# A change to a kernel

A Trainium2 kernel in raw Bass. Each change is traced through the code before it is run; then its result is given, and at the end why.

## The inputs

From the reference program:

~~~python
kernel_name = 'mk_adj_resnorm_d4_adj_256_a24c0c'
~~~

The reference program's inputs, by name, type and shape:

~~~text
x: float32 [4096, 256]
adj: int32 [4096, 4096]
L0_gnn_W: float32 [4, 256, 64]
L0_gnn_a: float32 [4, 128, 1]
L1_gnn_W: float32 [256, 256]
L1_gnn_a1: float32 [64]
L1_gnn_a2: float32 [64]
L2_gnn_W: float32 [256, 256]
L2_gnn_a_src: float32 [256, 1]
L2_gnn_a_dst: float32 [256, 1]
L2_gnn_W_bcdt: float32 [256, 384]
L2_gnn_b_bcdt: float32 [384]
L2_gnn_abp_w: float32 [128, 256]
L2_gnn_abp_b: float32 [256]
L2_gnn_cp_w: float32 [128, 1]
L2_gnn_cp_b: float32 [1]
L2_gnn_W_hz: float32 [256, 1024]
L2_gnn_b_hz: float32 [1024]
L2_gnn_out_w: float32 [512, 256]
L2_gnn_out_b: float32 [256]
L2_gnn_fe1_w: float32 [256, 512]
L2_gnn_fe1_b: float32 [512]
L2_gnn_fe_ln_g: float32 [512]
L2_gnn_fe_ln_b: float32 [512]
L2_gnn_fe2_w: float32 [512, 256]
L2_gnn_fe2_b: float32 [256]
L2_gnn_A: float32 [128]
L2_gnn_D: float32 [1]
L2_gnn_g1_w: float32 [512, 512]
L2_gnn_g1_b: float32 [512]
L2_gnn_g_ln_g: float32 [512]
L2_gnn_g_ln_b: float32 [512]
L2_gnn_g2_w: float32 [512, 256]
L2_gnn_g2_b: float32 [256]
L2_gnn_ln_g: float32 [256]
L2_gnn_ln_b: float32 [256]
L3_gnn_W: float32 [256, 256]
L3_gnn_b: float32 [256]
L3_gnn_a: float32 [256, 1]
~~~

## The kernel

This version passes the check below. Parts that the changes do not touch are left out, as marked.

~~~python
from contextlib import ExitStack
import concourse.bass as bass
from concourse import mybir
ds = bass.ds
ALU = mybir.AluOpType
ACT = mybir.ActivationFunctionType
AX = mybir.AxisListType
RMAX = bass.bass_isa.ReduceOp.max
F32 = mybir.dt.float32
BF16 = mybir.dt.bfloat16
FP8 = mybir.dt.float8e4
U8 = mybir.dt.uint8
U32 = mybir.dt.uint32
I32 = mybir.dt.int32
P = 128
N = 4096
F = 256
T = N // P
QT = 4
QUADS = T // QT
H = 4
D = F // H
C = D + 1
PARTS = 3
KW = PARTS * C
GT = 4
GI = GT * P
NG = N // GI
BITS = 8
Q = T // BITS
WORDS = GI // 4
ONE = 0x40404040
BIG = 2.0 ** 60
SLOPES = (0.01, 0.2, 0.2)
EPS = 1e-5
CHUNK = 8
FIRST_CHUNKS = T // CHUNK
POOL_CHUNKS = {0: 3, 1: 3, 2: 3, 3: 1}
UNITS = NG * BITS
PACKED_FIRST = QUADS
PACKING = (T - PACKED_FIRST) // GT
DI = 512
SD = 128
ET = 2
EI = ET * P
EG = T // ET
CREDIT = 2
NORM_LINKS = {1: 4, 2: 2, 3: 1, 4: 2}
def values_before(l):
    return sum(POOL_CHUNKS[m] + (H - 1) * NG for m in range(l))
class Chain:
    def __init__(self, sem):
        self.sem, self.start, self.local, self.base = sem, 0, 0, 0
    def enter(self, i, per):
        self.base, self.per, self.local = self.start + i * per, per, 0
    def settle(self):
        self.start += self.local
        self.base, self.local = self.start, 0
    def leave(self, trips):
        assert self.local == self.per, (self.local, self.per)
        self.start += trips * self.per
        self.base, self.local = self.start, 0
    def next(self):
        self.local += 1
        return self.base + self.local
def gnn_kernel(nc, A, out, last_layer=3):
    with ExitStack() as ctx:
        def sb(name, shape, dt=F32):
            return ctx.enter_context(nc.sbuf_tensor(name, shape, dt))
        def sem(name):
            return ctx.enter_context(nc.semaphore(name))
# ... lines 72 to 94 left out
        sums = sb("sums", [P, 2, GT, 2, C])
# ... lines 96 to 119 left out
            def __init__(self, view):
                self.view, self.at = view, 0
            def take(self, *shape):
                n = 1
                for d in shape:
                    n *= d
                piece = self.view[:, self.at:self.at + n]
                self.at += n
                assert self.at <= self.view.shape[1]
                names = "abc"[:len(shape)]
                if len(shape) == 1:
                    return piece
                return piece.rearrange(f"p ({' '.join(names)}) -> p {' '.join(names)}", **dict(zip(names, shape)))
# ... lines 133 to 161 left out
        attn_dram = nc.dram_tensor("attn_dram", [N, F], F32)[:, :]
        bank = [ctx.enter_context(nc.psum_tensor(f"bank{i}", [P, 512], F32)) for i in range(8)]
        src_dram = [nc.dram_tensor(f"src_dram{l}", [H * T, P], F32)[:, :] for l in range(3)]
# ... lines 165 to 200 left out
        s_sums = sem("sums_made")
# ... lines 202 to 213 left out
        E.out_ps, E.hs2, E.parts = sem("e_out_in_psum"), sem("e_hs2_made"), sem("e_parts_made")
        def wide_count(i, old):
            return i * (2 * ET) - (ET if old else 0)
        def T_count(i, n):
            return i * (3 * ET) - (2 - n) * ET
        E.wide_ps, E.var, E.rstd, E.norm = (sem(n) for n in ("e_wide_in_psum", "e_wide_var", "e_wide_rstd",
                                                             "e_wide_normed"))
# ... lines 221 to 227 left out
        SUMS = NG * H + 1
        @block.sync
        def _(sp):
            def load_vector(dst, src):
                sp.dma_start(dst, src.partition_broadcast(P)).then_inc(s_w, 16)
            def load_weights(l):
# ... lines 234 to 248 left out
                elif l == 2:
                    load_vector(avec[:, 0, :], A["L2_gnn_a_src"][:, 0])
                    load_vector(avec[:, 1, :], A["L2_gnn_a_dst"][:, 0])
                else:
                    load_vector(avec[:, 0, :], A["L3_gnn_a"][:, 0])
                    load_vector(bvec[:, :], A["L3_gnn_b"])
            def load_adj(t):
                for half in range(2):
                    sp.wait_ge(s_adjbf, t * 2 + (half - 1))
                    sp.dma_start(adj_in[:, half, :], A["adj"][ds(t * P, P), half * 2048:(half + 1) * 2048])\
                        .then_inc(s_adj[half], 16)
            def score_rows(l):
                sp.wait_ge(s_src, l + 1)
                sp.dma_start(src_dram[l], srcT[:, :]).then_inc(s_srcst, 16)
                sp.wait_ge(s_srcst, 16 * (l + 1))
                flat = src_dram[l].rearrange("a b -> (a b)")
                def load(slot, grp):
                    sp.dma_start(srow[:, slot, :], flat[ds(grp * GI, GI)].partition_broadcast(P))\
                        .then_inc(s_srow[slot], 16)
                def load_next(gg, slot):
                    sp.wait_ge(s_above, (gg * 2 + (l * H * NG + slot - 1)) * BITS)
                    load(slot, gg * 2 + slot)
                first = 0
                if l == 0:
                    load(0, 0)
                    load(1, 1)
                    with sp.Fori(0, PACKING // 2) as gg:
                        for slot in range(2):
                            for i in range(GT):
                                load_adj(gg * (2 * GT) + (PACKED_FIRST + slot * GT + i))
                            load_next(gg + 1, slot)
                    first = 1 + PACKING // 2
                with sp.Fori(first, H * NG // 2) as gg:
                    for slot in range(2):
                        load_next(gg, slot)
            def dense2():
                def store(begin, end):
                    sp.dma_start(attn_dram[:, begin:end].rearrange("(t p) f -> p t f", p=P),
                                 attn2[:, :, begin:end]).then_inc(E.stored, 16)
                def load(*matrices):
                    for name, m in matrices:
                        sp.dma_start(m, A[f"L2_gnn_{name}"].rearrange("(k p) f -> p k f", p=P))\
                            .then_inc(E.weights, 16)
# ... lines 292 to 307 left out
                for name, r in row.items():
                    src = A[f"L2_gnn_{name}"]
                    src = src[:, 0] if name == "cp_w" else src
                    sp.dma_start(r, src.partition_broadcast(P)).then_inc(E.rows, 16)
                def load_attention(g):
                    sp.dma_start(hatt, attn_dram[ds(g * EI, EI), :].rearrange("(t p) f -> p t f", p=P))\
                        .then_inc(E.hatt, 16)
                load_attention(0)
                with sp.Fori(1, EG) as g:
                    sp.wait_ge(E.T_ps, g * (3 * ET) - 2 * ET + ET)
                    sp.wait_ge(E.parts, g)
                    load_attention(g)
            sp.dma_start(x[:, :, :], A["x"].rearrange("(t p) f -> p t f", p=P)).then_inc(s_x, 16)
            load_weights(0)
            for half in range(2):
                sp.dma_start(adj_in[:, half, :], A["adj"][0:P, half * 2048:(half + 1) * 2048])\
                    .then_inc(s_adj[half], 16)
            with sp.Fori(1, PACKED_FIRST) as t:
                load_adj(t)
            for l in range(4):
# ... lines 328 to 341 left out
        loaded_weights = [16 * 10, 16 * 19, 16 * 22, 16 * 25]
        def value_parts(eng, chain, vtmp, kind, j0, n, p, slot):
            big, rest = vtmp[:, 0, 0:n, :], vtmp[:, 1, 0:n, :]
            e = emul[:, kind, ds(p, 1), ds(j0, n)].rearrange("p a n -> p n a")
            part = [values[:, slot, ds(j0, n), kind * KW + i * C:kind * KW + (i + 1) * C] for i in range(PARTS)]
            eng.tensor_copy(big[:, :, D:C], e)
            eng.tensor_tensor(big[:, :, 0:D], h[:, ds(j0, n), ds(p * D, D)],
# ... lines 349 to 359 left out
            eng.nop(nofuse=True)
            return eng.tensor_tensor(part[2], rest, part[1], ALU.subtract)
        VALUE_LINKS = 4
        @block.gpsimd
        def _(pool):
            chain = Chain(s_pool)
            pool.memset(exponents[:, 1:1 + GT], -1.0)
            for i, signal in enumerate((s_quot, s_quot)):
                pool.memset(credits[:, i:i + 1], 0.0).then_inc(signal, 1)
# ... lines 369 to 375 left out
            for k in range(BITS):
                last = pool.tensor_scalar(powers[:, k, :], ident[:, :], float(2 ** k), None, ALU.mult)
            last.then_inc(s_const, 1)
            chain.settle()
            def make_rstd(l, q):
                pool.wait_ge(s_var, q + ((l - 1) * QUADS + 1))
                pool.nop(nofuse=True)
                pool.tensor_scalar(lnst[:, :, 8:9], lnst[:, :, 7:8], EPS, None, ALU.add).then_inc(s_pool, 1)
                pool.wait_ge(s_pool, chain.next())
                pool.tensor_tensor(lnst[:, :, 9:10], lnst[:, :, 8:9],
                                   minus_half.unsqueeze(2).to_broadcast([P, QT, 1]), ALU.pow)\
                    .then_inc(s_rstd, 1)
            def rstd_of_quads(l):
                with pool.Fori(0, QUADS) as q:
                    chain.enter(q, 1)
                    make_rstd(l, q)
                chain.leave(QUADS)
            def stage_x():
                pool.wait_ge(s_x, 16)
                with pool.Fori(0, QUADS) as q:
                    pool.wait_ge(s_xtps, q * 2 + 1)
                    pool.nop(nofuse=True)
                    pool.tensor_copy(xs, x[:, ds(q * QT, QT), :]).then_inc(s_xmade, QT)
            def global_max(l):
                n = H if l < 3 else 1
                pool.wait_ge(s_pmax, l + 1)
                pool.partition_all_reduce(smax[:, 1, 0:n], smax[:, 0, 0:n], P, RMAX).then_inc(s_max, 1)
            def first_values(l):
                if l < 3:
                    pool.wait_ge(s_exps, l + 1)
                else:
                    pool.wait_ge(s_emul, 1)
                with pool.Fori(0, POOL_CHUNKS[l]) as c:
                    chain.enter(c, VALUE_LINKS)
                    value_parts(pool, chain, vtmp_pool, 0, c * CHUNK, CHUNK, 0, 0).then_inc(s_vals, 1)
                chain.leave(POOL_CHUNKS[l])
            def quotient(l, p, g, par):
                target = attn2 if l == 2 else h
                pool.wait_ge(s_sums, p * NG + g + (l * SUMS + 3))
                pool.nop(nofuse=True)
                dst = target[:, ds(g * GT, GT), ds(p * D, D)]
                if l < 3:
                    c = [cmul[:, s, ds(p, 1), ds(g * GT, GT)].rearrange("p a n -> p n a")
                         .to_broadcast([P, GT, C]) for s in range(2)]
                    pool.tensor_tensor(quot[:, 0], sums[:, par, :, 0, :], c[0], ALU.mult)
                    pool.tensor_tensor(quot[:, 1], sums[:, par, :, 1, :], c[1], ALU.mult)\
                        .then_inc(s_pool, 1)
                    pool.wait_ge(s_pool, chain.next())
# ... lines 424 to 431 left out
                    pool.nop(nofuse=True)
                else:
                    total, inverse = sums[:, par, :, 0, :], quot[:, 1, :, 0:1]
                    pool.tensor_scalar(quot[:, 0, :, 0:1], total[:, :, D:C],
                                       2e-38, None, ALU.max).then_inc(s_pool, 1)
                    pool.wait_ge(s_pool, chain.next())
                    pool.nop(nofuse=True)
# ... lines 439 to 442 left out
                done = pool.tensor_tensor(dst, total[:, :, 0:D],
                                          inverse.to_broadcast([P, GT, D]), ALU.mult)
                done.then_inc(s_quot, 1)
            def attention(l):
                kinds = 2 if l < 3 else 1
                per_group = VALUE_LINKS * kinds + (3 if l < 3 else 2)
                for p in range(H if l < 3 else H - 1):
                    links = per_group - (0 if p < H - 1 else VALUE_LINKS * kinds)
                    if p < H - 1:
                        pool.wait_ge(s_unit, p * UNITS + (CREDIT + l * H * UNITS))
                    with pool.Fori(0, NG // 2) as gg:
                        for par in range(2):
                            g = gg * 2 + par
                            chain.enter(g, links)
                            if p < H - 1:
                                for kind in range(kinds):
                                    made = value_parts(pool, chain, vtmp_pool, kind, g * GT, GT, p + 1, 1 - p % 2)
                                made.then_inc(s_vals, 1)
                            quotient(l, p, g, par)
                    chain.leave(NG)
                if l < 3:
                    return
                quotient(3, H - 1, 0, 0)
                quotient(3, H - 1, 1, 1)
                make_rstd(4, 0)
                chain.settle()
                with pool.Fori(1, NG // 2) as gg:
                    chain.enter(gg - 1, 2 * (2 + 1))
                    for par in range(2):
                        quotient(3, H - 1, gg * 2 + par, par)
                        make_rstd(4, gg * 2 + (par - 1))
                chain.leave(NG // 2 - 1)
                make_rstd(4, QUADS - 1)
                chain.settle()
            def rstd(stats, waits, at, signal):
                pool.wait_ge(waits, at)
                pool.nop(nofuse=True)
                pool.tensor_scalar(stats[:, 8:9], stats[:, 7:8], EPS, None, ALU.add).then_inc(s_pool, 1)
                pool.wait_ge(s_pool, chain.next())
                pool.nop(nofuse=True)
                pool.tensor_tensor(stats[:, 9:10], stats[:, 8:9], minus_half, ALU.pow).then_inc(signal, 1)
            def dense2():
                pool.wait_ge(E.stored, 32)
                pool.wait_ge(E.rows, 16 * (4 + len(row)))
                def scale_wide(at, tiles, gain, shift):
                    for t in range(ET):
                        pool.wait_ge(E.norm, at + (t + 1))
                        pool.tensor_tensor(tiles[:, t, :], tiles[:, t, :], row[gain], ALU.mult).then_inc(s_pool, 1)
                        pool.wait_ge(s_pool, chain.next())
                        pool.tensor_tensor(tiles[:, t, :], tiles[:, t, :], row[shift], ALU.add).then_inc(E.lin, 1)
                def step(i, new, old):
# ... lines 494 to 501 left out
                    if old:
                        pool.wait_ge(E.hatt, i * 16)
                        pool.wait_ge(E.henh, i)
                        pool.tensor_tensor(fused, hatt, hs2, ALU.subtract)
                        pool.tensor_tensor(base, henh, hs2, ALU.add).then_inc(E.parts, 1)
                        pool.wait_ge(E.gate, i)
                        pool.nop(nofuse=True)
# ... lines 509 to 515 left out
                        for t in range(ET):
# ... lines 517 to 525 left out
                            pool.tensor_tensor(xt, xt, fused[:, t:t + 1, :], ALU.add).then_inc(E.x, 1)
                step(0, True, False)
                chain.settle()
                with pool.Fori(1, EG) as i:
                    chain.enter(i - 1, 2 * ET + 2 * ET + 2 + 3 * ET)
                    step(i, True, True)
                chain.leave(EG - 1)
                step(EG, False, True)
                chain.settle()
            for l in range(last_layer + 1):
                if l == 3:
                    dense2()
                if l > 0:
                    rstd_of_quads(l)
                else:
                    stage_x()
                global_max(l)
# ... lines 543 to 549 left out
        def _(act):
            def dense(l, q):
                for half in range(2):
                    act.wait_ge(s_xtps, q * 2 + (l * 2 * QUADS + half + 2))
                    act.activation(xT[:, 2 * half:2 * half + 2].rearrange("p t k n -> p (t k n)"), bank[half][:, :],
                                   ACT.Copy).then_inc(s_xt, 1)
                if l > 0:
# ... lines 557 to 565 left out
            def tanh_rows(q):
                act.wait_ge(s_tanhin, q + 1)
                for i in range(QT):
                    last = act.activation(ex[:, i, :], low[:, i, :], ACT.Tanh,
                                          accum_out=scores[:, 0, ds(q * QT + i, 1)])
                last.then_inc(s_tanh, 1)
            def elu_exp(q):
                act.wait_ge(s_elumin, q + 1)
                act.activation(ex, low, ACT.Exp).then_inc(s_eluexp, 1)
            def stats(l):
                if l < 3:
                    act.wait_ge(s_srcps, l + 1)
                    act.activation(srcT[:, :], bank[4][:, 0:P], ACT.Copy).then_inc(s_src, 1)
                act.wait_ge(s_shift, l + 1)
                e, c = (m[:, :, :, :].rearrange("p k h t -> p k (h t)") for m in (emul, cmul))
                if l < 3:
                    act.activation(e[:, 1], e[:, 0], ACT.Exp, scale=SLOPES[l])
                    act.activation(e[:, 0], e[:, 0], ACT.Exp)
                    act.activation(c, c, ACT.Exp).then_inc(s_exps, 1)
                else:
                    act.activation(emul[:, 0, 0, :], emul[:, 0, 0, :], ACT.Exp).then_inc(s_exps, 1)
            def attention(l):
                with act.Fori(0, H // 2) as pp:
                    for slot in range(2):
                        p = pp * 2 + slot
                        act.activation(kpass[:, slot:slot + 1, :], kscores[:, ds(p, 1), :], ACT.Copy)\
                            .then_inc(s_kpass, 1)
                        act.wait_ge(s_kpass, p + (l * H + 1))
                        act.nop(nofuse=True)
                        with act.Fori(0, NG // 2) as gg:
                            for par in range(2):
                                act.wait_ge(s_srow[par], (p * (NG // 2) + gg + (l * H * NG // 2 + 1)) * 16)
                                act.nop(nofuse=True)
                                for k in range(BITS):
                                    act.wait_ge(s_sides, (p * NG + gg * 2) * BITS
                                                + (l * H * UNITS + par * BITS + k - 1 + CREDIT))
                                    act.nop(nofuse=True)
                                    for q in range(Q):
                                        last = act.activation(
                                            above[:, k % 2, q, :], srow[:, par, :], ACT.Relu, scale=BIG,
                                            bias=kpass[:, slot, q * BITS + k:q * BITS + k + 1], saturate=False)
                                    last.then_inc(s_above, 1)
            def dense2():
                act.wait_ge(E.ready, 1)
                def copy_T(at, scale):
                    for t in range(ET):
                        act.wait_ge(E.T_ps, at + (t + 1))
                        act.activation(wideT[:, t].rearrange("p k n -> p (k n)"), bank[(7, 5)[t]][:, :],
                                       ACT.Copy, scale=scale).then_inc(E.T, 1)
                def tanhs(at, out_tiles, tiles):
                    for t in range(ET):
                        act.wait_ge(E.lin, at + (t + 1))
                        act.activation(out_tiles[t], tiles[:, t, :], ACT.Tanh, scale=0.5).then_inc(E.tanh, 1)
                def gates(i, b):
                    act.wait_ge(E.hz_ps, i * 4 + b + 1)
                    if b >= 2:
                        act.wait_ge(E.uT, i * 4 + (b - 1))
                    act.activation(h_part[:, b % 2, :], bank[1 + b % 2][:, 0:EI], ACT.Identity,
                                   bias=c_hz[:, b:b + 1])
                    act.activation(z_part[:, b % 2, :], bank[1 + b % 2][:, EI:2 * EI], ACT.Identity,
                                   bias=c_hz[:, 4 + b:5 + b])
                    act.activation(z_tanh[:, b % 2, :], bank[1 + b % 2][:, EI:2 * EI], ACT.Tanh, scale=0.5,
                                   bias=c_hz_half[:, b:b + 1]).then_inc(E.z_tanh, 1)
                def step(i, new, old):
# ... lines 630 to 659 left out
                    if old:
                        act.wait_ge(E.gate_in, i)
                        act.activation(gate, gate, ACT.Tanh, scale=0.5).then_inc(E.gate, 1)
                step(0, True, False)
                with act.Fori(1, EG) as i:
                    step(i, True, True)
                step(EG, False, True)
            for l in range(last_layer + 1):
                if l == 3:
                    dense2()
                if l == 1:
# ... lines 671 to 674 left out
                    dense(l, QUADS - 1)
                elif l == 3:
                    dense(l, 0)
                    with act.Fori(1, QUADS) as q:
                        tanh_rows(q - 1)
                        dense(l, q)
                    tanh_rows(QUADS - 1)
                else:
                    with act.Fori(0, QUADS) as q:
                        dense(l, q)
# ... lines 685 to 693 left out
        def _(pe):
            def dense(l, q):
                for half in range(2):
                    for i in (2 * half, 2 * half + 1):
                        pe.wait_ge(s_xmade, q * QT + (l * T + i + 1))
                        for k in range(2):
                            last = pe.transpose(bank[half][:, (i % 2 * 2 + k) * P:(i % 2 * 2 + k + 1) * P],
                                                xs[:, i, k * P:(k + 1) * P], ident[:, :])
                    last.then_inc(s_xtps, 1)
                pe.wait_ge(s_h, q * QT + (l * T + 1))
                width = F + 2 * H if l < 3 else F
                for i in range(QT):
                    pe.wait_ge(s_xt, q * 2 + (l * 2 * QUADS + i // 2 + 1))
# ... lines 707 to 710 left out
            def pack(t):
                for half in range(2):
                    pe.wait_ge(s_adjbf, t * 2 + half + 1)
                    pe.wait_ge(s_packed, t * 2 + (half + 1))
                    pe.nop(nofuse=True)
                    for q in range(2):
                        for k in range(BITS):
                            j = q * BITS + k
                            last = pe.matmul(bank[6 + half][:, q * P:(q + 1) * P],
                                             adj_bf[:, half, j * P:(j + 1) * P], powers[:, k, :],
                                             start=(k == 0), stop=(k == BITS - 1))
                    last.then_inc(s_packmm, 1)
            def src_rows(l):
                pe.wait_ge(s_h, T * (l + 1) + 1)
                pe.transpose(bank[4][:, 0:P], scores[:, 0:H, :].rearrange("p h t -> p (h t)"), ident[:, :])\
                    .then_inc(s_srcps, 1)
            def group(l, slot, par, at, packing=None):
                for k in range(BITS):
                    pe.wait_ge(s_sides, at * BITS + (l * H * UNITS + k + 1 + CREDIT))
                    pe.nop(nofuse=True)
                    for q in range(Q):
                        v = values[:, slot, q * BITS + k, :]
                        first, final = (k == 0 and q == 0), (k == BITS - 1 and q == Q - 1)
                        for it in range(GT):
                            acc = bank[GT * par + it]
                            rows = slice(it * P, (it + 1) * P)
                            if l < 3:
                                pe.matmul(acc[:, 0:KW], pos[:, k % 2, q, :].bitcast(FP8)[:, rows], v[:, 0:KW],
                                          start=first, stop=final, skip_group_check=True)
                                last = pe.matmul(acc[:, KW:2 * KW], neg[:, k % 2, q, :].bitcast(FP8)[:, rows],
                                                 v[:, KW:2 * KW], start=False, stop=final, skip_group_check=True)
                            else:
                                last = pe.matmul(acc[:, 0:KW], edge[:, k % 2, q, :].bitcast(FP8)[:, rows],
                                                 v[:, 0:KW], start=first, stop=final)
                    last.then_inc(s_unit, 1)
                    if packing is not None and k % 2 == 0:
                        pack(packing + k // 2)
            def one_pass(l, slot, p):
                pe.wait_ge(s_vals, p * NG + (values_before(l) + POOL_CHUNKS[l]))
                pe.nop(nofuse=True)
                with pe.Fori(0, NG // 2) as gg:
                    for par in range(2):
                        pe.wait_ge(s_sums, p * NG + gg * 2 + (l * SUMS + par + 1))
                        pe.nop(nofuse=True)
                        group(l, slot, par, p * NG + gg * 2 + par)
            def attention(l):
                pe.wait_ge(s_vfirst, sum(FIRST_CHUNKS - POOL_CHUNKS[m] for m in range(l + 1)))
                if l > 0:
                    with pe.Fori(0, H // 2) as pp:
                        for slot in range(2):
                            one_pass(l, slot, pp * 2 + slot)
                    return
                pe.wait_ge(s_vals, POOL_CHUNKS[0])
                for begin, end in ((0, PACKING), (PACKING, NG)):
                    with pe.Fori(begin, end) as g:
                        pe.wait_ge(s_sums, g + 2)
                        pe.nop(nofuse=True)
                        group(0, 0, 0, g, g * GT + PACKED_FIRST if begin == 0 else None)
                pe.wait_ge(s_sums, NG + 2)
                for p in range(1, H):
                    one_pass(0, p % 2, p)
            def dense2():
                pe.wait_ge(E.weights, 16 * 8)
                def product(dst, lhsT, rhs):
                    for k in range(len(lhsT)):
                        last = pe.matmul(dst, lhsT[k], rhs[k], start=(k == 0), stop=(k == len(lhsT) - 1))
                    return last
                def rows(m, t):
                    return [m[:, k, t * P:(t + 1) * P] for k in range(m.shape[1])]
                def blocks(m, a=None, b=None):
                    return [m[:, k, a:b] for k in range(m.shape[1])]
                def transposes(t, sources):
                    for i, src in enumerate(sources):
                        last = pe.transpose(bank[(7, 5)[t]][:, i * P:(i + 1) * P], src, ident[:, :])
                    last.then_inc(E.T_ps, 1)
                def cut(tile, n):
                    return [tile[:, i * P:(i + 1) * P] for i in range(n)]
                def g1_product(i, t):
                    pe.wait_ge(E.T, T_count(i, 0) + (t + 1))
                    product(bank[3 + t][:, :], blocks(wideT[:, t]), blocks(m_g1)).then_inc(E.wide_ps, 1)
                def step(i, new, old):
# ... lines 792 to 851 left out
                    if new:
# ... lines 853 to 862 left out
                        last.then_inc(E.fe2_ps, 1)
                step(0, True, False)
                with pe.Fori(1, EG) as i:
                    step(i, True, True)
                step(EG, False, True)
            pe.wait_ge(s_const, 2)
            pe.wait_ge(s_x, 16)
# ... lines 870 to 885 left out
        def _(dve):
            chain = Chain(s_dve)
            def fold_weights(l):
                dve.wait_ge(s_w, loaded_weights[l])
                for k in range(2):
                    for s in range(2):
                        if l < 3:
# ... lines 893 to 896 left out
                            if l < 2:
                                dve.tensor_reduce(weights[:, k, col:col + H],
                                                  product.rearrange("p (h d) -> p h d", h=H), AX.X, ALU.add)\
                                    .then_inc(s_dve, 1)
                                dve.wait_ge(s_dve, chain.next())
                            else:
                                for hd in range(H):
                                    dve.tensor_reduce(weights[:, k, col + hd:col + hd + 1], product,
                                                      AX.X, ALU.add).then_inc(s_dve, 1)
                                    dve.wait_ge(s_dve, chain.next())
                chain.settle()
                dve.memset(credits[:, 8 + l:9 + l], 0.0).then_inc(s_wfix, 1)
            def convert(t):
                for half in range(2):
                    dve.wait_ge(s_adj[half], (t + 1) * 16)
                    dve.wait_ge(s_packmm, t * 2 + (half + 1))
                    dve.tensor_scalar(adj_bf[:, half, :], adj_in[:, half, :], 0, None, ALU.is_gt)\
                        .then_inc(s_adjbf, 1)
            def store_packed(t):
                for half in range(2):
                    dve.wait_ge(s_packmm, t * 2 + (half + 1 + CREDIT))
                    dve.tensor_copy(packed_bytes[:, 2 * half:2 * half + 2, ds(t * P, P)],
                                    bank[6 + half][:, 0:2 * P].rearrange("p (q n) -> p q n", q=2))\
                        .then_inc(s_packed, 1)
            def pack(t):
                convert(t)
                store_packed(t)
            def norm_first(l, q):
                if l == 1:
                    dve.tensor_scalar(low, h[:, ds(q * QT, QT), :], 0.0, None, ALU.min).then_inc(s_elumin, 1)
            def norm_stats(l, q):
                xq, hq = (m[:, ds(q * QT, QT), :] for m in (x, h))
                if l == 1:
# ... lines 930 to 937 left out
                    dve.nop(nofuse=True)
                elif l in (2, 4):
                    dve.tensor_tensor(xq, xq, hq, ALU.add).then_inc(s_dve, 1)
                    dve.wait_ge(s_dve, chain.next())
# ... lines 942 to 950 left out
            def normalize(l, q):
                if l <= last_layer:
                    dve.wait_ge(s_xtps, q * 2 + (l * 2 * QUADS + 1))
                    if isinstance(q, int) and q == 0:
                        if l > 1:
                            dve.wait_ge(s_xkept, (l - 1) * QUADS)
                    else:
                        dve.wait_ge(s_xkept, q + (l - 1) * QUADS)
                dve.wait_ge(s_rstd, q + ((l - 1) * QUADS + 1))
                for i in range(QT):
                    xt = x[:, ds(q * QT + i, 1), :]
                    normed = xs[:, i:i + 1, :] if l <= last_layer else xt
                    dve.tensor_scalar(normed, xt, lnst[:, i, 6:7], lnst[:, i, 9:10], ALU.subtract, ALU.mult)\
                        .then_inc(s_xmade, 1)
            def between(l):
                norm_first(l, 0)
                norm_stats(l, 0)
                if l == 3:
# ... lines 969 to 982 left out
                    chain.settle()
                    return
                chain.settle()
                with dve.Fori(1, QUADS) as q:
# ... lines 987 to 992 left out
            def tanh_in(q):
                dve.wait_ge(s_h, q * QT + (3 * T + 1 + QT))
                dve.tensor_tensor(low, h[:, ds(q * QT, QT), :], bvec[:, :].unsqueeze(1).to_broadcast([P, QT, F]),
                                  ALU.add).then_inc(s_tanhin, 1)
            def tanh_scores(q):
                dve.wait_ge(s_tanh, q + 1)
                dve.tensor_tensor(low, ex, avec[:, 0:1, :].to_broadcast([P, QT, F]), ALU.mult).then_inc(s_dve, 1)
                dve.wait_ge(s_dve, chain.next())
                dve.tensor_reduce(scores[:, H, ds(q * QT, QT)], low, AX.X, ALU.add).then_inc(s_dve, 1)
                dve.wait_ge(s_dve, chain.next())
            def rest_of_first_values(l):
                with dve.Fori(POOL_CHUNKS[l], FIRST_CHUNKS) as c:
                    chain.enter(c - POOL_CHUNKS[l], VALUE_LINKS)
                    value_parts(dve, chain, vtmp_dve, 0, c * CHUNK, CHUNK, 0, 0).then_inc(s_vfirst, 1)
                chain.leave(FIRST_CHUNKS - POOL_CHUNKS[l])
                dve.wait_ge(s_vfirst, sum(FIRST_CHUNKS - POOL_CHUNKS[m] for m in range(l + 1)))
            def stats(l):
                n = H if l < 3 else 1
                if l < 3:
                    dve.wait_ge(s_h, T * (l + 1) + 1)
                src, dst = scores[:, 0:H, :], scores[:, H:H + n, :]
                dve.tensor_reduce(smax[:, 0, 0:n], dst, AX.X, ALU.max).then_inc(s_pmax, 1)
                dve.wait_ge(s_max, l + 1)
                top = smax[:, 1, 0:n].unsqueeze(2).to_broadcast([P, n, T])
                shifted = dve.tensor_tensor(emul[:, 0, 0:n, :], dst, top, ALU.subtract)
                if l == 3:
                    shifted.then_inc(s_shift, 1)
                    dve.tensor_scalar(zrow[:, 0, 0, :], scores[:, 0, :], 0.0, None, ALU.not_equal).then_inc(s_dve, 1)
                    dve.wait_ge(s_dve, chain.next())
                    dve.wait_ge(s_exps, 4)
                    for hd in range(1, H):
                        last = dve.tensor_tensor(emul[:, 0, hd, :], emul[:, 0, 0, :], zrow[:, 0, 0, :], ALU.mult)
                    last.then_inc(s_dve, 1)
                    dve.wait_ge(s_dve, chain.next())
                    dve.tensor_copy(emul[:, 0, 0, :], emul[:, 0, 1, :]).then_inc(s_emul, 1)
                    chain.settle()
                    dve.wait_ge(s_emul, 1)
                    rest_of_first_values(l)
                    return
                z, az, m = (zrow[:, i] for i in range(3))
                dve.tensor_tensor(z, src, top, ALU.add).then_inc(s_dve, 1)
                dve.wait_ge(s_dve, chain.next())
                dve.tensor_scalar(az, z, SLOPES[l], None, ALU.mult).then_inc(s_dve, 1)
                dve.wait_ge(s_dve, chain.next())
                dve.tensor_tensor(m, z, az, ALU.max).then_inc(s_dve, 1)
                dve.wait_ge(s_dve, chain.next())
                dve.tensor_tensor(cmul[:, 0], z, m, ALU.subtract)
                dve.tensor_tensor(cmul[:, 1], az, m, ALU.subtract)
                dve.tensor_scalar(kscores[:, :, :], dst, BIG, None, ALU.mult).then_inc(s_shift, 1)
                chain.settle()
                dve.wait_ge(s_exps, l + 1)
                with dve.Fori(0, FIRST_CHUNKS) as c:
                    chain.enter(c, VALUE_LINKS + 1)
                    value_parts(dve, chain, vtmp_dve, 1, c * CHUNK, CHUNK, 0, 0).then_inc(s_dve, 1)
                    dve.wait_ge(s_dve, chain.next())
                chain.leave(FIRST_CHUNKS)
                rest_of_first_values(l)
            def evacuate(l, half, slot, count):
                kinds = 2 if l < 3 else 1
                dve.wait_ge(s_unit, count * BITS + (l * H * UNITS + CREDIT))
                dve.wait_ge(s_quot, count + (l * H * NG + CREDIT - 1))
                for it in range(GT):
                    parts = bank[GT * half + it][:, 0:kinds * KW].rearrange("p (k a c) -> p k c a", k=kinds, a=PARTS)
                    last = dve.tensor_reduce(sums[:, slot, it, 0:kinds, :], parts, AX.X, ALU.add)
                last.then_inc(s_sums, 1)
            LINKS = {0: 2 * BITS, 1: 2 * BITS, 2: 2 * BITS, 3: 0}
            def output_norm(q, k):
                xq, hq = (m[:, ds(q * QT, QT), :] for m in (x, h))
                if k == 2:
                    dve.wait_ge(s_quot, q + (4 * H * NG - NG + 1 + CREDIT))
                    dve.tensor_tensor(xq, xq, hq, ALU.add).then_inc(s_dve, 1)
                elif k == 3:
                    dve.wait_ge(s_dve, chain.next())
                    dve.nop(nofuse=True)
                    for i in range(QT):
                        last = dve.bn_stats(lnst[:, i, 0:6], x[:, ds(q * QT + i, 1), :].squeeze(1))
                    last.then_inc(s_dve, 1)
                elif k == 4:
                    dve.wait_ge(s_dve, chain.next())
                    dve.nop(nofuse=True)
                    for i in range(QT):
                        last = dve.bn_aggr(lnst[:, i, 6:8], lnst[:, i, 0:6])
                    last.then_inc(s_var, 1)
                elif k in (6, 7):
                    dve.wait_ge(s_rstd, q + (3 * QUADS + 1))
                    for i in (0, 1) if k == 6 else (2, 3):
                        xt = x[:, ds(q * QT + i, 1), :]
                        dve.tensor_scalar(xt, xt, lnst[:, i, 6:7], lnst[:, i, 9:10], ALU.subtract, ALU.mult)\
                            .then_inc(s_xmade, 1)
            def group(l, g, gg, par, banks_before, packing=None, norm=None):
                if norm is None:
                    chain.enter(g, LINKS[l])
                else:
                    chain.enter(norm, 2)
                for k in range(BITS):
                    unit = g * BITS + (l * H * UNITS + k)
                    r = k % 2
                    shift = (6 - k, ALU.logical_shift_left) if k <= 6 else (1, ALU.logical_shift_right)
                    words = packed[:, :, ds(gg * (2 * WORDS) + par * WORDS, WORDS)]
                    if l == 3:
                        dve.wait_ge(s_unit, unit - 1 + CREDIT)
                        dve.tensor_scalar(edge[:, r], words, shift[0], ONE, shift[1], ALU.bitwise_and)\
                            .then_inc(s_sides, 1)
                    else:
                        dve.tensor_scalar(edge[:, r], words, shift[0], ONE, shift[1], ALU.bitwise_and)\
                            .then_inc(s_dve, 1)
                        dve.wait_ge(s_dve, chain.next())
                        dve.wait_ge(s_above, unit + 1)
                        dve.wait_ge(s_unit, unit - 1 + CREDIT)
                        dve.tensor_tensor(pos[:, r], edge[:, r], above[:, r].bitcast(U32), ALU.bitwise_and)\
                            .then_inc(s_dve, 1)
                        dve.wait_ge(s_dve, chain.next())
                        dve.tensor_tensor(neg[:, r], edge[:, r], pos[:, r], ALU.bitwise_xor).then_inc(s_sides, 1)
                    if k == (1 if packing is None else 0) and banks_before is not None:
                        evacuate(l, banks_before, 1 - par, g)
                    if packing is not None and k % 2 == 0:
                        convert(packing + k // 2)
                    if packing is not None and k % 2 == 1:
                        store_packed(packing + k // 2)
                    if norm is not None:
                        output_norm(norm, k)
            def one_pass(l, p, first=0):
                with dve.Fori(first, NG // 2) as gg:
                    for par in range(2):
                        group(l, p * NG + gg * 2 + par, gg, par, 1 - par)
            def attention(l):
                if l == 0:
                    for begin, end in ((0, PACKING // 2), (PACKING // 2, NG // 2)):
                        with dve.Fori(begin, end) as gg:
                            for par in range(2):
                                group(0, gg * 2 + par, gg, par, 0,
                                      gg * (2 * GT) + (PACKED_FIRST + par * GT) if begin == 0 else None)
                    evacuate(0, 0, 1, NG)
                    group(0, NG, 0, 0, None)
                    group(0, NG + 1, 0, 1, 0)
                    one_pass(0, 1, 1)
                    with dve.Fori(2, H) as p:
                        one_pass(0, p)
                elif l < 3:
                    with dve.Fori(0, H) as p:
                        one_pass(l, p)
                else:
                    with dve.Fori(0, H - 1) as p:
                        one_pass(l, p)
                    last_pass = (H - 1) * NG
                    for par in range(2):
                        group(3, last_pass + par, 0, par, 1 - par)
                    with dve.Fori(1, NG // 2) as gg:
                        for par in range(2):
                            group(3, gg * 2 + (last_pass + par), gg, par, 1 - par, norm=gg * 2 + (par - 2))
                    chain.leave(NG - 2)
                    evacuate(3, 1, 1, H * NG)
                    for q in (QUADS - 2, QUADS - 1):
                        for k in range(BITS):
                            output_norm(q, k)
                    chain.settle()
                    return
                if LINKS[l]:
                    chain.leave(H * NG)
                evacuate(l, 1, 1, H * NG)
            def dense2():
                dve.wait_ge(E.rows, 16 * (4 + len(row)))
                dve.tensor_tensor(row["b_bcdt"][:, 2 * SD:], row["b_bcdt"][:, 2 * SD:], row["A"], ALU.add)\
                    .then_inc(s_dve, 1)
                dve.wait_ge(s_dve, chain.next())
                dve.tensor_scalar(ecol[:, 24:25], c_cp, 1.0, None, ALU.add).then_inc(s_dve, 1)
                dve.wait_ge(s_dve, chain.next())
                dve.tensor_scalar(c_d_twice, c_d, 2.0, None, ALU.mult)
                dve.tensor_scalar(c_hz_half, c_hz[:, 4:8], 0.5, None, ALU.mult).then_inc(E.ready, 1)
                chain.settle()
                def both(name):
                    return row[name].unsqueeze(1).to_broadcast([P, ET, row_widths[name]])
                def stats(tile, st, signal):
                    n = tile.shape[-1]
                    dve.bn_stats(st[:, 0:6], tile).then_inc(s_dve, 1)
                    dve.wait_ge(s_dve, chain.next())
                    dve.nop(nofuse=True)
                    dve.bn_aggr(st[:, 6:8], st[:, 0:6]).then_inc(signal, 1)
                def wide_in(at, which, tiles, bias):
                    for t in range(ET):
                        dve.wait_ge(E.wide_ps, at + (t + 1))
                        dve.tensor_tensor(tiles[:, t, :], bank[3 + t][:, :], row[bias], ALU.add).then_inc(s_dve, 1)
                        dve.wait_ge(s_dve, chain.next())
                        dve.nop(nofuse=True)
                        stats(tiles[:, t, :], est[:, which, t, :], E.var)
                def wide_norm(at, which, tiles):
                    for t in range(ET):
                        dve.wait_ge(E.rstd, at + (t + 1))
                        dve.tensor_scalar(tiles[:, t, :], tiles[:, t, :], est[:, which, t, 6:7],
                                          est[:, which, t, 9:10], ALU.subtract, ALU.mult).then_inc(E.norm, 1)
                def wide_silu(at, tanh_tiles, tiles):
                    for t in range(ET):
                        dve.wait_ge(E.tanh, at + (t + 1))
                        dve.scalar_tensor_tensor(out=tiles[:, t, :], in0=tanh_tiles[t], scalar=1.0,
                                                 in1=tiles[:, t, :], op0=ALU.add, op1=ALU.mult).then_inc(E.silu, 1)
                def gated(i, b):
                    dve.wait_ge(E.z_tanh, i * 4 + b + 1)
                    dve.scalar_tensor_tensor(out=z_part[:, b % 2, :], in0=z_tanh[:, b % 2, :], scalar=1.0,
                                             in1=z_part[:, b % 2, :], op0=ALU.add, op1=ALU.mult)\
                        .then_inc(s_dve, 1)
                    dve.wait_ge(s_dve, chain.next())
                    dve.scalar_tensor_tensor(out=uT[:, b, :], in0=z_part[:, b % 2, :], scalar=c_d_twice,
                                             in1=h_part[:, b % 2, :], op0=ALU.add, op1=ALU.mult)\
                        .then_inc(E.uT, 1)
                def step(i, new, old):
                    if new:
                        for t in range(ET):
# ... lines 1200 to 1202 left out
                            dve.wait_ge(s_dve, chain.next())
                            dve.tensor_reduce(ecol[:, 16 + t:17 + t], bcdt[:, t, 2 * SD:3 * SD], AX.X, ALU.max,
                                              negate=True).then_inc(E.top, 1)
                        for t in range(ET):
# ... lines 1207 to 1223 left out
                    if new:
                        for t in range(ET):
                            dve.tensor_tensor(c_prod, bcdt[:, t, SD:2 * SD], row["cp_w"], ALU.mult)\
                                .then_inc(s_dve, 1)
                            dve.wait_ge(s_dve, chain.next())
                            dve.tensor_reduce(ecol[:, 26 + t:27 + t], c_prod, AX.X, ALU.add).then_inc(s_dve, 1)
                            dve.wait_ge(s_dve, chain.next())
                            dve.tensor_tensor(ecol[:, 22 + t:23 + t], ecol[:, 26 + t:27 + t],
# ... lines 1232 to 1247 left out
                    if new:
                        dve.wait_ge(E.out_ps, i + 1)
                        if old:
                            dve.wait_ge(E.parts, i)
                        dve.scalar_tensor_tensor(out=hs2, in0=bank[0][:, :].rearrange("p (t f) -> p t f", t=ET),
                                                 scalar=0.5, in1=both("out_b"), op0=ALU.mult, op1=ALU.add)\
                            .then_inc(s_dve, 1)
                        dve.wait_ge(s_dve, chain.next())
                        for t in range(ET):
                            last = dve.tensor_scalar(hs2[:, t, :], hs2[:, t, :], ecol[:, 22 + t:23 + t], None,
                                                     ALU.mult)
                        last.then_inc(E.hs2, 1)
# ... lines 1260 to 1262 left out
                    if old:
# ... lines 1264 to 1267 left out
                        for t in range(ET):
                            dve.wait_ge(E.frstd, (i - 1) * ET + (t + 1))
                            dve.tensor_scalar(fused[:, t, :], fused[:, t, :], est[:, 2, t, 6:7],
                                              est[:, 2, t, 9:10], ALU.subtract, ALU.mult).then_inc(E.fnorm, 1)
                step(0, True, False)
                chain.settle()
                with dve.Fori(1, EG) as i:
                    chain.enter(i - 1, 10 * ET + 5)
                    step(i, True, True)
                chain.leave(EG - 1)
                step(EG, False, True)
                chain.settle()
                dve.wait_ge(E.x, T)
            for i, signal in enumerate((s_sides, s_sides, s_h, s_packed, s_packed)):
                dve.memset(credits[:, 3 + i:4 + i], 0.0).then_inc(signal, 1)
            for it in range(GT):
                dve.memset(bank[it][:, :], 0.0)
                last = dve.memset(bank[GT + it][:, :], 0.0)
            last.then_inc(s_const, 1)
            dve.memset(credits[:, 2:3], 0.0).then_inc(s_sums, 1)
            for l in range(last_layer + 1):
                if l == 3:
                    dense2()
                fold_weights(l)
                if l == 0:
                    with dve.Fori(0, QUADS) as t:
                        pack(t)
                else:
                    dve.wait_ge(s_quot, l * H * NG + CREDIT)
                    between(l)
# ... lines 1298 to 1304 left out
def kernel(**inputs):
# ... lines 1306 to 1308 left out
    from concourse.bass_utils import run_bass_kernel_spmd as _run
    nc = _bacc.Bacc("TRN2", target_bir_lowering=False, num_devices=1)
    arrays, args = {}, {}
    for name, a in inputs.items():
        a = _np.ascontiguousarray(a)
        arrays[f"in_{name}_dram"] = a
        args[name] = nc.dram_tensor(f"in_{name}_dram", a.shape, _mybir.dt.from_np(a.dtype),
                                    kind="ExternalInput").ap()
    out = nc.dram_tensor("out_0_dram", (N, F), F32, kind="ExternalOutput").ap()
    gnn_kernel(nc, args, out)
    r = _run(nc, [arrays], core_ids=[0])
    return r.results[0]["out_0_dram"]
~~~

## The check

Each version is built for the chip and then run in the instruction-level simulator with its race detector on. The run must end, and the outputs must be finite and agree with the reference within bounds. A version can fail by a data race, a semaphore race, a deadlock, NaN or inf, wrong values, a read of memory that it has not written, or a refusal by the build. The simulator fills memory that was never written with NaN and refuses most reads of bytes that still belong to an earlier tile.

## Change 1, to the kernel above

~~~diff
--- before.py
+++ after.py
@@ -1047,13 +1047,17 @@
                     dve.wait_ge(s_dve, chain.next())
                 chain.leave(FIRST_CHUNKS)
                 rest_of_first_values(l)
-            def evacuate(l, half, slot, count):
+            def sum_parts(l, half, slot, it):
                 kinds = 2 if l < 3 else 1
+                parts = bank[GT * half + it][:, 0:kinds * KW].rearrange("p (k a c) -> p k c a", k=kinds, a=PARTS)
+                return dve.tensor_reduce(sums[:, slot, it, 0:kinds, :], parts, AX.X, ALU.add)
+            def banks_ready(l, count):
                 dve.wait_ge(s_unit, count * BITS + (l * H * UNITS + CREDIT))
                 dve.wait_ge(s_quot, count + (l * H * NG + CREDIT - 1))
+            def evacuate(l, half, slot, count):
+                banks_ready(l, count)
                 for it in range(GT):
-                    parts = bank[GT * half + it][:, 0:kinds * KW].rearrange("p (k a c) -> p k c a", k=kinds, a=PARTS)
-                    last = dve.tensor_reduce(sums[:, slot, it, 0:kinds, :], parts, AX.X, ALU.add)
+                    last = sum_parts(l, half, slot, it)
                 last.then_inc(s_sums, 1)
             LINKS = {0: 2 * BITS, 1: 2 * BITS, 2: 2 * BITS, 3: 0}
             def output_norm(q, k):
@@ -1103,8 +1107,15 @@
                             .then_inc(s_dve, 1)
                         dve.wait_ge(s_dve, chain.next())
                         dve.tensor_tensor(neg[:, r], edge[:, r], pos[:, r], ALU.bitwise_xor).then_inc(s_sides, 1)
-                    if k == (1 if packing is None else 0) and banks_before is not None:
-                        evacuate(l, banks_before, 1 - par, g)
+                    if packing is not None or banks_before != 1 - par:
+                        if k == (1 if packing is None else 0) and banks_before is not None:
+                            evacuate(l, banks_before, 1 - par, g)
+                    elif 1 <= k <= GT:
+                        if k == 1:
+                            banks_ready(l, g)
+                        summed = sum_parts(l, banks_before, 1 - par, k - 1)
+                        if k == GT:
+                            summed.then_inc(s_sums, 1)
                     if packing is not None and k % 2 == 0:
                         convert(packing + k // 2)
                     if packing is not None and k % 2 == 1:
~~~

### Trace

1. The diff, hunk by hunk.
- Hunk 1 splits `evacuate` into `sum_parts` (one `tensor_reduce` from `bank[GT * half + it]` into `sums[:, slot, it]`), `banks_ready` (waits on `s_unit` and `s_quot`) and a new `evacuate` that calls both and increments `s_sums`.
- Hunk 2, in the DVE `group`: calls with `packing` set or `banks_before != 1 - par` keep the old code. The others call `banks_ready` at k=1, run one `sum_parts` at each of k=1..4, and increment `s_sums` at k=4. It touches banks 0 to 7, `sums`, `s_unit`, `s_quot` and `s_sums`.

2. Hunk 1. The new `evacuate` emits the same two waits, four reduces with it=0..3 and one increment, in the old order. Shapes and operands are unchanged: one fp32 PSUM input read by VectorE, output in SBUF.

3. Constants: N=4096, T=32, GT=4, GI=512, NG=8, BITS=8, UNITS=64, QUADS=8, PACKING=(32-8)//4=6, SUMS=33, CREDIT=2.

4. Which calls take which branch?
- Layer 0, g=0..5: `packing` is set, old branch at k=0.
- g=6 (par 0, `banks_before` 0): 0 != 1, old branch at k=1.
- g=7 (gg=3, par 1, `banks_before` 0, `packing` None since begin=3): `1 - par` is 0, so the condition is false and the call takes the new branch.
- `group(0, NG, 0, 0, None)`: None != 1, old branch, nothing evacuated.
- `group(0, NG + 1, 0, 1, 0)`: new branch.
- Every `one_pass` call and every layer 3 call passes `1 - par`: new branch.

The count of `s_sums` increments is one per evacuating call, as before; only the position moves from k=1 to k=4.

5. What PE needs from `s_sums` in `one_pass`. The line is `pe.wait_ge(s_sums, p * NG + gg * 2 + (l * SUMS + par + 1))`, so global group G waits for l·33+G+1. DVE posts one credit at the start, and evacuate(count=G) brings the value to l·33+G+2, counting a count=0 evacuation. PE group G therefore needs the increment of count G-1, made inside DVE group G-1, which frees the banks of group G-2, the same parity as G. For l=1: G=0 waits 34, met by the closing evacuate of layer 0 (count 32 gives 34). G=5 waits 39, made in DVE group 4. G=31 waits 65, made in DVE group 30.

6. Can DVE group G-1 reach k=4 without PE group G? DVE unit k waits `dve.wait_ge(s_unit, unit - 1 + CREDIT)`. With two credits on `s_unit` (implied by every `+ CREDIT` wait; the posting line is not printed), this means PE has finished `unit - 1` units, which is up to unit k-2 of the same group. DVE group G-1 at k=4 needs PE units 0..2 of group G-1, and PE group G-1 needs the increment from DVE group G-2. No cycle forms in `one_pass`. PE group G cannot write those banks until the k=4 increment, attached to the last of four in-order reduces, so the spread reads stay covered.

7. Layer 0, first pass, uses a different PE wait: `pe.wait_ge(s_sums, g + 2)` followed by `group(0, 0, 0, g, ...)`. Here par is always 0, so every group of this pass accumulates in banks 0 to 3, and PE group g needs the evacuation of count g, made inside DVE group g itself. Values: the credit gives 1, DVE group 0 gives 2 (PE g=0 waits 2), DVE group 5 gives 7 (PE g=5 waits 7), DVE group 6 gives 8 at k=1 (PE g=6 waits 8).

8. g=6 under the old branch: DVE k=0 waits `s_unit >= 49` and k=1 waits `s_unit >= 50`, which is 48 PE units plus 2, all from groups 0..5. The evacuate waits `s_unit >= 6*8+2 = 50`, also met. The increment to 8 comes before any need for PE group 6.

9. Does g=7 still close? PE group 7 waits `s_sums >= 9`. The increment to 9 now sits at k=4 of DVE group 7. DVE waits per unit, with unit = 56+k:
- k=0: `s_unit >= 57`, met by group 6.
- k=1: `s_unit >= 58`, 56 units plus 2, met once group 6 ends. `banks_ready(0, 7)` waits 58 on `s_unit` and `7+0+2-1 = 8` on `s_quot`; the reduce of bank 0 follows.
- k=2: `s_unit >= 58 - 1 + 2 = 59`. The value 59 needs a 57th PE unit, which is unit 0 of PE group 7.

PE sits at `pe.wait_ge(s_sums, g + 2)` with `s_sums` at 8. DVE sits at `s_unit >= 59` with `s_unit` at 58. Only `last.then_inc(s_unit, 1)` in PE `group` raises `s_unit`, and only DVE raises `s_sums`. Each waits on the other on every schedule.

10. Check of the credit count on `s_unit`, because step 9 depends on it. The old `evacuate` waits `count * BITS + CREDIT` for count full groups, and layer 0 unit 0 waits `s_unit >= 1` before PE has run any unit. With exactly two credits the evacuate wait equals completed groups; a larger credit would let it read banks early. Even three credits would only move the stall to k=3 (60 needed), still short of k=4. The posting lines are left out, but the arithmetic of the printed waits fixes the value at 2.

11. Anything earlier than the stall? Groups 0..6 run the same instruction stream as before. In group 7 the reduce of bank 0 at k=1 follows both waits, and PE is parked, so no bank conflict arises. Pool's `quotient(0, 0, g, par)` waits `s_sums >= g+3` and simply blocks at g=6 (needs 9).

12. The remaining places. `group(0, NG + 1, 0, 1, 0)` is G=9; PE group 9 waits 10, posted by `evacuate(0, 0, 1, NG)`, and PE group 10 waits 11, made at k=4 of DVE group 9, which closes as in step 6. In layer 3, `output_norm` at k=2 waits `s_quot >= q + 123` for q=G-26, the quotient of group 24+q = G-2, which needs the count G-1 increment from DVE group G-1, already past. No chain counts change, since the reduces carry no `s_dve` links.

13. Weighing. The steady-state passes stay ordered. The one fault is group 7 of layer 0, where `par` 1 and `banks_before` 0 satisfy `banks_before == 1 - par` although PE reuses banks 0 to 3 and waits for that evacuation before it starts. The cycle between `s_sums >= 9` and `s_unit >= 59` is certain and is reached before any output. The run is expected to stop in a deadlock.

Verdict before the run: it deadlocks (chance of passing: 2 in 100).

### Result

The version deadlocked.

~~~text
DeadlockException: Deadlock detected!
simulate(): machine quiescent with 9 timeline(s) still parked — deadlock:
  Core 0: PE waits for DVE, DVE waits for PE.
  The program has branches, so an instruction said to be still to come may never run.
  Core 0: PE is stuck at I-6823 (EventSemaphore, just before kernel.py:738): sums_made (Sem138) is 8 and must be >= 9. DVE I-13193 (TensorReduce, kernel.py:1053) adds 1 on each pass of its loop, and DVE is stuck in that loop at I-13257; 21 more instructions would add to it.
  Core 0: DVE is stuck at I-13257 (TensorTensor, kernel.py:1106): unit_multiplied (Sem137) is 58 and must be >= 59. PE I-6861 (Matmult, kernel.py:740) adds 1 on each pass of its loop, and PE is stuck in that loop at I-6823; 151 more instructions would add to it.
  Core 0: ACT is stuck at I-4858 (EventSemaphore, just before kernel.py:604): sides_made (Sem136) is 60 and must be >= 61. DVE I-13180 (TensorTensor, kernel.py:1109) adds 1 on each pass of its loop, and DVE is stuck in that loop at I-13257; 143 more instructions would add to it.
  Core 0: SP is stuck at I-16112 (FusedRegOps, just before kernel.py:266): above_made (Sem135) is 60 and must be >= 64. ACT I-4764 (Activation, kernel.py:604) adds 1 on each pass of its loop, and ACT is stuck in that loop at I-4858; 9
~~~

## Why change 1 failed

Another version passed the same check. Against the failing version:

~~~diff
--- before.py
+++ after.py
@@ -1083,7 +1083,7 @@
                         xt = x[:, ds(q * QT + i, 1), :]
                         dve.tensor_scalar(xt, xt, lnst[:, i, 6:7], lnst[:, i, 9:10], ALU.subtract, ALU.mult)\
                             .then_inc(s_xmade, 1)
-            def group(l, g, gg, par, banks_before, packing=None, norm=None):
+            def group(l, g, gg, par, banks_before, packing=None, norm=None, at_once=False):
                 if norm is None:
                     chain.enter(g, LINKS[l])
                 else:
@@ -1107,10 +1107,10 @@
                             .then_inc(s_dve, 1)
                         dve.wait_ge(s_dve, chain.next())
                         dve.tensor_tensor(neg[:, r], edge[:, r], pos[:, r], ALU.bitwise_xor).then_inc(s_sides, 1)
-                    if packing is not None or banks_before != 1 - par:
+                    if at_once:
                         if k == (1 if packing is None else 0) and banks_before is not None:
                             evacuate(l, banks_before, 1 - par, g)
-                    elif 1 <= k <= GT:
+                    elif 1 <= k <= GT and banks_before is not None:
                         if k == 1:
                             banks_ready(l, g)
                         summed = sum_parts(l, banks_before, 1 - par, k - 1)
@@ -1132,7 +1132,7 @@
                         with dve.Fori(begin, end) as gg:
                             for par in range(2):
                                 group(0, gg * 2 + par, gg, par, 0,
-                                      gg * (2 * GT) + (PACKED_FIRST + par * GT) if begin == 0 else None)
+                                      gg * (2 * GT) + (PACKED_FIRST + par * GT) if begin == 0 else None, at_once=True)
                     evacuate(0, 0, 1, NG)
                     group(0, NG, 0, 0, None)
                     group(0, NG + 1, 0, 1, 0)
~~~

The rule comes from the code. In layer 0's first pass PE runs every group as `group(0, 0, 0, g, ...)` in banks 0 to 3, behind `pe.wait_ge(s_sums, g + 2)`, so DVE group g must post its evacuation before it needs any PE unit of group g. In the original kernel DVE group 7 evacuated at k=1, where `s_unit >= 58` is met by 56 finished units plus 2 credits.

The test `banks_before != 1 - par` is false for g=7 (`par` 1, `banks_before` 0, `packing` None), so the increment of `s_sums` from 8 to 9 moves to k=4. At k=2, unit 58, `dve.wait_ge(s_unit, unit - 1 + CREDIT)` asks for 59, which needs PE's first unit of group 7, while PE waits for 9. The message shows both: I-6823 at 8 of 9, I-13257 at 58 of 59. ACT and SP stall behind them.

The repair adds `at_once` and passes `at_once=True` for groups 0 to 7, which restores the evacuation at k=0 or k=1. The guard `banks_before is not None` keeps group `NG` out of the spread branch. This cures the cycle.

The waits cannot be met on any schedule, so a chip would hang too (not run); the Trainium skill, Debugging Trainium Hangs, names unsatisfiable semaphore waits as a cause of hangs.

The trace in hindsight. Step 4 found that g=7 enters the new branch, step 7 found PE's wait `g + 2`, and step 9 closed the cycle at 8 of 9 and 58 of 59, the values in the message. Steps 6, 9 and 10 rested on left-out lines for the credits on `s_unit`; step 9's "Only" holds apart from those credits. The reported 58, which is 56 plus 2, settles the count at two. The trace named no second fault. The passing version keeps the spread reduces in `one_pass`, layer 3 and group `NG + 1`, which agrees with steps 6 and 12 in the simulator.

To carry over. When a semaphore increment moves later in a loop under a condition inferred from argument values, evaluate the condition at every call site, including first-pass groups that reuse one set of banks. For each, check that the waits now ahead of the increment need nothing that the engine waiting on it issues only after that wait.
